# Recurrent token mixing, then a top-two expert feed-forward with residual

A Trainium2 kernel in raw Bass, and a series of changes to it. Each change is traced through the code, then its result is given.

The kernel runs an attention-like recurrence over eight chunks of 512 tokens, scatters each token's rows into per-expert regions in DRAM, and runs the expert network over 32 pair blocks of 256 rows and 7 single blocks of 128 rows. For each block the sync engine loads `slot_in[i]`, the tensor engine transposes it and does the matmuls from fp16 high and low parts, scalar and vector engines split and gate the results, and gpsimd computes gates and destinations and scatters the rows to `y_dram`. Buffers alternate by block parity `i`, and PSUM is divided into four two-bank tensors `bankA` to `bankD`. Counting semaphores order all of it: `slot_loaded`, `slot_t_ps`, `slot_lo_ready`, `y_ps`, `y_sb`, `meta_ready` and `y_scattered` each count blocks or DMA completions. A tail sums each token's two expert rows, multiplies by the recurrence output and adds `x`.

## The inputs

The reference program's inputs, by name, type and shape:

~~~text
L0_attn_x: float32 [8, 512, 256]
L0_attn_Wq: float32 [256, 256]
L0_attn_Wv: float32 [256, 256]
L0_attn_Wg: float32 [256, 256]
L0_attn_Wo: float32 [256, 256]
L0_attn_beta: float32 [16]
L0_attn_ln_g: float32 [256]
L0_attn_ln_b: float32 [256]
L0_ffn_router_weight: float32 [8, 256]
L0_ffn_w_in: float32 [8, 1024, 256]
L0_ffn_w_out: float32 [8, 256, 512]
L0_ffn_bias: float32 [256]
~~~

## The kernel

This version passes the check below. Parts that the changes do not touch are left out, as marked.

~~~python
from contextlib import ExitStack
import numpy as np
import concourse.bass as bass
from concourse import mybir
F32, F16, I32 = mybir.dt.float32, mybir.dt.float16, mybir.dt.int32
ALU, ACT, AX = mybir.AluOpType, mybir.ActivationFunctionType, mybir.AxisListType
P = 128
B, S, D = 8, 512, 256
T = B * S
NT = T // P
KD = D // P
TPC = S // P
CH = B
NH = 16
E, HID, TOPK = 8, 512, 2
KH = HID // P
BLOCK = 256
SB = BLOCK // P
PAIRS = TOPK * T // BLOCK
SINGLES = E - 1
BLOCKS = PAIRS + SINGLES
UNIT_ROWS = P
LIST = PAIRS + E
REGION = T + BLOCK
SLOTS = E * REGION + BLOCK
META = 4
ROW = D + META
EW = KD * 2 * HID + KH * D
W_CHUNKS = CH - 2
PIECES = 4
PIECE = E * EW // (W_CHUNKS * PIECES)
STAGES = 4
X_EARLY = 7
AHEAD = 4
GROUPS = 2
GT = NT // GROUPS
GC = CH // GROUPS
WSCALE = 16.0
EPS = 1e-5
MASKED = -3.0e38
ROWS_OUT = TOPK * T
NO_ROW = float(ROWS_OUT + 1)
N_SCATTERS = TOPK * NT
SCATTERS_FIRST = 14
SCATTERS_EACH = 8
def repeat(eng, peeled, end, stride, body):
    for i in range(0, peeled, stride):
        body(i)
    with eng.Fori(peeled, end - stride + 1, stride) as i:
        body(i)
def units(b):
    return SB if not isinstance(b, int) or b < PAIRS else 1
def scatters_before(b, i):
    if not isinstance(b, int):
        return b if i == 0 else b - 1
    return sum(units(a) for a in range(i, b, 2))
def build(nc, x, wq, wv, wg, wo, beta, ln_g, ln_b, router, w_exp, bias, out):
    ctx = ExitStack()
    with ctx:
        def sb(name, shape, dt=F32):
            return ctx.enter_context(nc.sbuf_tensor(name, shape, dt))
        def sem(name):
            return ctx.enter_context(nc.semaphore(name))
        slots_dram = nc.dram_tensor("slots_dram", (SLOTS, ROW), F32).ap()
        y_dram = nc.dram_tensor("y_dram", (ROWS_OUT, D), F32).ap()
# ... lines 66 to 74 left out
        WORK = 5 * KD * S + STAGES * PIECE
        work = sb("work", [P, WORK])
        at = [0]
        def part(raw, words):
            at[0] += words
            return raw[:, at[0] - words:at[0]]
        def recurrence_buffers(raw):
            n = KD * S
            return (part(raw, n).rearrange("p (m n) -> p m n", m=KD),
                    part(raw, n).rearrange("p (m n) -> p m n", m=KD),
                    part(raw, n // 2).bitcast(F16).rearrange("p (m n) -> p m n", m=KD),
                    part(raw, n // 2).bitcast(F16).rearrange("p (m n) -> p m n", m=KD))
# ... lines 87 to 89 left out
        early_buffers = recurrence_buffers(work)
        wst = part(work, STAGES * PIECE).rearrange("p (s n) -> p s n", s=STAGES)
        assert at[0] == WORK and X_EARLY * TPC * D == WORK - 2 * KD * S
        wat_st = work[:, 0:4 * KD * D].rearrange("p (a k d) -> p a k d", a=4, k=KD)
        at[0] = 0
        slot_in = [part(rows_raw, SB * ROW).rearrange("p (s r) -> p s r", r=ROW) for _ in range(2)]
        xT = [part(rows_raw, KD * BLOCK).bitcast(F16).rearrange("p (q n) -> p q n", q=2 * KD)
              for _ in range(2)]
        sil = [part(rows_raw, 2 * BLOCK).rearrange("p (m n) -> p m n", m=2) for _ in range(2)]
        g32 = [part(rows_raw, 2 * BLOCK).rearrange("p (m n) -> p m n", m=2) for _ in range(2)]
        g_hi = [part(rows_raw, KH * BLOCK // 2).bitcast(F16).rearrange("p (m n) -> p m n", m=KH)
                for _ in range(2)]
        g_lo = [part(rows_raw, KH * BLOCK // 2).bitcast(F16).rearrange("p (m n) -> p m n", m=KH)
                for _ in range(2)]
        ys = [part(rows_raw, SB * D).rearrange("p (s d) -> p s d", d=D) for _ in range(2)]
        half_bias = part(rows_raw, D)
        is_first, gate_c, dest_f = [[part(rows_raw, SB) for _ in range(2)] for _ in range(3)]
        dest = [part(rows_raw, SB).bitcast(I32) for _ in range(2)]
        one_in = part(rows_raw, SINGLES * META).rearrange("p (n r) -> p n r", r=META)
        one_first, one_gate, one_dest_f = [part(rows_raw, SINGLES) for _ in range(3)]
        one_dest = part(rows_raw, SINGLES).bitcast(I32)
        one_spare = part(rows_raw, SINGLES)
        assert at[0] <= NT * ROW
        at[0] = 0
        y_in = [part(w_raw, TPC * TOPK * D).rearrange("p (t c d) -> p t c d", t=TPC, c=TOPK)
                for _ in range(CH)]
        x_late = part(w_raw, (CH - X_EARLY) * TPC * D).rearrange("p (t d) -> p t d", d=D)
        assert at[0] <= E * EW
        res = [a[:, :, 0, :] for a in y_in]
        def x_of(c):
            return (x_early[:, c * TPC:(c + 1) * TPC, :] if c < X_EARLY else
                    x_late[:, (c - X_EARLY) * TPC:(c - X_EARLY + 1) * TPC, :])
        at[0] = (E - 3) * EW // 2
        def routing(shape, dims, dt=F32, words=None):
            a = part(w_raw, (words or int(np.prod(shape))))
            a = a.bitcast(dt) if dt is not F32 else a
            return a.rearrange(f"p ({' '.join(dims)}) -> p {' '.join(dims)}", **dict(zip(dims, shape)))
        by_tile, by_expert = ((NT, E), "te"), ((GROUPS, E, GT), "get")
# ... lines 128 to 165 left out
        bankA, bankB, bankC, bankD = [
            ctx.enter_context(nc.psum_tensor(f"bank{n}", [P, 2, 512], F32)) for n in "ABCD"]
        AB = [bankA, bankB]
# ... lines 169 to 172 left out
        def gt_ps(i):
            return AB[i][:, 0, :].rearrange("p (m n) -> p m n", m=KH)
        def flat(a):
            return a.rearrange("p m n -> p (m n)")
        first_slots_ps = bankB[:, 0, :].rearrange("p (k n) -> p k n", k=KD)
        def slots_ps_of(b, i):
            return first_slots_ps if isinstance(b, int) and b == 0 else slots_ps[i]
# ... lines 180 to 189 left out
        logits_done, route_step, chosen_ready, ranks_done = map(
            sem, ("logits_done", "route_step", "chosen_ready", "ranks_done"))
        tops_ready, th_ready, routed = map(sem, ("tops_ready", "th_ready", "routed"))
        blocks_ready, rows_scattered, pads_filled = map(
            sem, ("blocks_ready", "rows_scattered", "pads_filled"))
        v_ps, q_ps, g_ps, yt_ps, zt_ps, o_ps = map(
            sem, ("v_ps", "q_ps", "g_ps", "yt_ps", "zt_ps", "o_ps"))
        states_ready, prod_ready, ybn_done, y_var, y_rstd, z_ready = map(
            sem, ("states_ready", "prod_ready", "ybn_done", "y_var", "y_rstd", "z_ready"))
        w_ready, gate_ready, p_ready, p_hi_ready, p_lo_ready, s_ready = map(
            sem, ("w_ready", "gate_ready", "p_ready", "p_hi_ready", "p_lo_ready", "s_ready"))
        w_hi_ready, w_lo_ready = sem("w_hi_ready"), sem("w_lo_ready")
        x_early_loaded, x_late_loaded = sem("x_early_loaded"), sem("x_late_loaded")
        slot_loaded = [sem(f"slot_loaded{i}") for i in range(2)]
        slot_t_ps, slot_hi_ready, slot_lo_ready, h_ps, y_ps, y_sb = map(
            sem, ("slot_t_ps", "slot_hi_ready", "slot_lo_ready", "h_ps", "y_ps", "y_sb"))
        sil_ready, g_ready, g_hi_ready, g_split = map(
            sem, ("sil_ready", "g_ready", "g_hi_ready", "g_split"))
        one_h_ps, one_sil, one_g, one_gt_ps, one_g_hi, one_split = map(
            sem, ("one_h_ps", "one_sil", "one_g", "one_gt_ps", "one_g_hi", "one_split"))
        meta_ready, one_meta_loaded, one_meta_ready = map(
            sem, ("meta_ready", "one_meta_loaded", "one_meta_ready"))
        y_scattered = [sem(f"y_scattered{i}") for i in range(2)]
        y_loaded = [sem(f"y_loaded{c}") for c in range(CH)]
        moe_sum, moe_silu, gated, dve_added = map(
            sem, ("moe_sum", "moe_silu", "gated", "dve_added"))
        stored = sem("stored")
        x_v = x.rearrange("(t p) d -> p t d", p=P)
        out_v = out.rearrange("(t p) d -> p t d", p=P)
        y_v = y_dram.rearrange("(t p c) d -> p t c d", p=P, c=TOPK)
        slots_v = slots_dram.rearrange("(n p) r -> p n r", p=P)
        w_exp_v = w_exp.rearrange("p (n w) -> p n w", w=PIECE)
        block = ctx.enter_context(nc.Block())
        @block.sync
        def _(sp):
            def load_x(g):
                for i in range(2):
                    if not isinstance(g, int) or g >= 2:
                        sp.wait_ge(x_loaded[i], g * 8)
                    sp.dma_start(xst[:, bass.ds(g * TPC + i * TPC, TPC), :],
                                 x_v[:, bass.ds(g * TPC + i * TPC, TPC), :]).then_inc(x_loaded[i], 16)
            repeat(sp, 2, CH, 2, load_x)
            def load_w(c):
                for i in range(PIECES):
                    if not isinstance(c, int) or c * PIECES + i >= STAGES:
                        sp.wait_ge(w_lo_ready, c * PIECES + (i + 1 - STAGES))
                    sp.dma_start(wst[:, i % STAGES, :], w_exp_v[:, bass.ds(c * PIECES + i, 1), :].rearrange(
                        "p a w -> p (a w)")).then_inc(wst_loaded[i % STAGES], 16)
            for c in range(3):
                load_w(c)
            sp.wait_ge(blocks_ready, 1)
            no_tokens = fill32[:, :].unsqueeze(1).to_broadcast([P, SB, ROW])
            sp.dma_start(slots_v[:, E * REGION // P:, :], no_tokens).then_inc(pads_filled, 16)
            for e in range(E):
                row = sp.value_load(pad_row[0:1, e:e + 1], min_val=0, max_val=SLOTS - BLOCK)
                sp.dma_start(slots_dram[bass.ds(row, BLOCK), :].rearrange("(s p) r -> p s r", p=P),
                             no_tokens).then_inc(pads_filled, 16)
            with sp.Fori(3, W_CHUNKS) as c:
                load_w(c)
            sp.wait_ge(pads_filled, 16 * (E + 1))
            sp.wait_ge(rows_scattered, 16 * N_SCATTERS)
            def load_slots(b, i):
                if not isinstance(b, int) or b >= 2:
                    sp.wait_ge(slot_t_ps, b - 1)
                if not isinstance(b, int) or 2 <= b < PAIRS + 2:
                    sp.wait_ge(meta_ready, b - 1)
                row = sp.value_load(blk_row[0:1, bass.ds(b, 1)], min_val=0, max_val=E * REGION // P)
                sp.dma_start(slot_in[i][:, 0:units(b), :], slots_v[:, bass.ds(row, units(b)), :])\
                  .then_inc(slot_loaded[i], 16)
            def two(b):
                load_slots(b, 0)
                load_slots(b + 1, 1)
                for c in range(b - 2, min(b, X_EARLY)) if isinstance(b, int) and b >= 2 else ():
                    if c == 0:
                        sp.wait_ge(w_lo_ready, W_CHUNKS * PIECES)
                        sp.wait_ge(o_ps, CH)
                    tiles = slice(c * TPC, (c + 1) * TPC)
                    sp.dma_start(x_early[:, tiles, :], x_v[:, tiles, :]).then_inc(x_early_loaded, 16)
                if isinstance(b, int) and b == X_EARLY + 1:
                    for n in range(SINGLES):
                        row = sp.value_load(blk_row[0:1, PAIRS + n:PAIRS + n + 1], min_val=0,
                                            max_val=E * REGION // P)
                        sp.dma_start(one_in[:, n:n + 1, :], slots_v[:, bass.ds(row, 1), D:ROW])\
                          .then_inc(one_meta_loaded, 16)
            repeat(sp, X_EARLY + 3, PAIRS, 2, two)
            for b in range(PAIRS, BLOCKS):
                load_slots(b, b % 2)
            sp.wait_ge(y_ps, BLOCKS)
            sp.dma_start(x_late, x_v[:, X_EARLY * TPC:, :]).then_inc(x_late_loaded, 16)
            for i in range(2):
                sp.wait_ge(y_scattered[i], 16 * scatters_before(BLOCKS, i))
            for c in range(CH):
                sp.dma_start(y_in[c], y_v[:, c * TPC:(c + 1) * TPC, :, :]).then_inc(y_loaded[c], 16)
            for c in range(CH):
                sp.wait_ge(dve_added, c + 1)
                sp.dma_start(out_v[:, c * TPC:(c + 1) * TPC, :], res[c]).then_inc(stored, 16)
            sp.wait_ge(stored, 16 * CH)
        @block.gpsimd
        def _(pool):
            n = [0]
            def step(ins):
                n[0] += 1
                ins.then_inc(pool_step, 1)
                pool.wait_ge(pool_step, n[0])
            step(pool.memset(fill32[:, :], 0.0))
            step(pool.memset(fill32[:, D + META - 1:D + META], NO_ROW))
# ... lines 296 to 306 left out
            def rstd(i, var_ready, count, out_ready):
                pool.wait_ge(var_ready, count)
                pool.tensor_scalar(stat[i][:, 2, :], mv[i][:, :, 0], -1.0, None, ALU.mult)
                step(pool.tensor_scalar(stat[i][:, 0, :], mv[i][:, :, 1], EPS, None, ALU.add))
                step(pool.tensor_tensor(stat[i][:, 1, :], stat[i][:, 0, :], neg_half[:, :], ALU.pow))
                pool.tensor_tensor(stat[i][:, 2, :], stat[i][:, 2, :], stat[i][:, 1, :],
                                   ALU.mult).then_inc(out_ready, 1)
# ... lines 314 to 354 left out
            n_meta = n[0]
            def meta(b, i, first):
                pool.wait_ge(slot_loaded[i], b * 8 + 16 if i == 0 else b * 8 + 8)
                if not first:
                    pool.wait_ge(y_sb, b - 1)
                    pool.wait_ge(y_scattered[i], 16 * scatters_before(b, i))
                e_b = blk_e[:, bass.ds(b, 1)].to_broadcast([P, SB])
                pool.tensor_tensor(is_first[i][:, :], slot_in[i][:, :, D], e_b, ALU.subtract)\
                    .then_inc(pool_step, 1)
                pool.wait_ge(pool_step, b * 3 + n_meta + 1)
                pool.tensor_tensor(spare[:, i:i + 1], spare[:, 6:7], spare[:, 6:7], ALU.add)
                pool.tensor_scalar(is_first[i][:, :], is_first[i][:, :], 0.0, None, ALU.is_equal)\
                    .then_inc(pool_step, 1)
                pool.wait_ge(pool_step, b * 3 + n_meta + 2)
                pool.tensor_tensor(gate_c[i][:, :], slot_in[i][:, :, D + 1], is_first[i][:, :], ALU.mult)
                pool.tensor_tensor(dest_f[i][:, :], slot_in[i][:, :, D + 3], is_first[i][:, :], ALU.subtract)\
                    .then_inc(pool_step, 1)
                pool.wait_ge(pool_step, b * 3 + n_meta + 3)
                pool.tensor_tensor(gate_c[i][:, :], gate_c[i][:, :], slot_in[i][:, :, D + 2], ALU.add)
                pool.tensor_copy(dest[i][:, :], dest_f[i][:, :]).then_inc(meta_ready, 1)
            def meta_ones():
                pool.wait_ge(one_meta_loaded, 16 * SINGLES)
                before = n_meta + 3 * PAIRS
                pool.tensor_tensor(one_first, one_in[:, :, 0], blk_e[:, PAIRS:BLOCKS], ALU.subtract)\
                    .then_inc(pool_step, 1)
                pool.wait_ge(pool_step, before + 1)
                pool.tensor_scalar(one_first, one_first, 0.0, None, ALU.is_equal).then_inc(pool_step, 1)
                pool.wait_ge(pool_step, before + 2)
                pool.tensor_tensor(one_gate, one_in[:, :, 1], one_first, ALU.mult)
                pool.tensor_tensor(one_dest_f, one_in[:, :, 3], one_first, ALU.subtract)\
                    .then_inc(pool_step, 1)
                pool.wait_ge(pool_step, before + 3)
                pool.tensor_tensor(one_gate, one_gate, one_in[:, :, 2], ALU.add)
                pool.tensor_copy(one_dest, one_dest_f).then_inc(one_meta_ready, 1)
            def scatter_y(b, i):
                pool.wait_ge(y_sb, b + 1)
                ones = isinstance(b, int) and b >= PAIRS
                if not ones:
                    pool.wait_ge(meta_ready, b + 1)
                behind = one_spare[:, b - PAIRS:b - PAIRS + 1] if ones else spare[:, 2 + i:3 + i]
                pool.tensor_tensor(behind, spare[:, 6:7], spare[:, 6:7], ALU.add)
                for s in range(units(b)):
                    to = one_dest[:, b - PAIRS:b - PAIRS + 1] if ones else dest[i][:, s:s + 1]
                    pool.indirect_dma_start(
                        out=y_dram, out_offset=bass.IndirectOffsetOnAxis(to, 0),
                        in_=ys[i][:, s, :], in_offset=None,
                        bounds_check=ROWS_OUT - 1, oob_is_err=False).then_inc(y_scattered[i], 16)
            pool.wait_ge(rows_scattered, 16 * N_SCATTERS)
            meta(0, 0, True)
            meta(1, 1, True)
            scatter_y(0, 0)
            with pool.Fori(2, PAIRS - 1, 2) as b:
                meta(b, 0, False)
                scatter_y(b - 1, 1)
                meta(b + 1, 1, False)
                scatter_y(b, 0)
            meta_ones()
            scatter_y(PAIRS - 1, 1)
            pool.wait_ge(one_meta_ready, 1)
            for b in range(PAIRS, BLOCKS):
                scatter_y(b, b % 2)
        @block.scalar
        def _(act):
            act.dma_start(rt_st[:, :, :], router).then_inc(rt_loaded, 16)
            for n, a in enumerate((wq, wv, wg, wo)):
                act.dma_start(wat_st[:, n, :, :], a.rearrange("(k p) d -> p k d", p=P))\
                   .then_inc(wat_loaded, 16)
            for n, a in enumerate((beta, ln_g, ln_b)):
                act.dma_start(cols[:, n, :], a).then_inc(cols_loaded, 16)
            act.wait_ge(consts, 2)
            act.activation(spare[:, 3:4], spare[:, 2:3], ACT.Silu)
            act.wait_ge(rt_loaded, 16)
            act.activation(rt[:, :, 0, :], rt_st[:, :, :], ACT.Copy, scale=WSCALE).then_inc(rt_hi, 1)
            def norm_x(g):
                i = g % AHEAD
                act.wait_ge(x_rstd, g + 1)
                for j in range(g * TPC, (g + 1) * TPC):
                    last = act.activation(rows[:, j, 0:D], xst[:, j, :], ACT.Identity,
                                          bias=stat[i][:, 2, j % TPC:j % TPC + 1],
                                          scale=stat[i][:, 1, j % TPC:j % TPC + 1])
                last.then_inc(x_norm, 1)
            def high_xt(g, i):
                act.wait_ge(xt_ps, g + 1)
                act.activation(xnT[:, g, 0:KD, :], AB[i][:, :, :], ACT.Copy).then_inc(xt_hi_ready, 1)
            def route_gates(g):
                tiles = slice(g * GT, (g + 1) * GT)
                act.wait_ge(tops_ready, g + 1)
                act.activation(th[:, tiles], th[:, tiles], ACT.Tanh, scale=0.5 / WSCALE).then_inc(th_ready, 1)
# ... lines 443 to 456 left out
            def affine(c, buffers=early_buffers):
# ... lines 458 to 461 left out
                for m in range(KD):
                    act.activation(w[:, m, :], bankD[:, m, :], ACT.Identity, bias=cols[:, 2, m:m + 1],
                                   scale=cols[:, 1, m:m + 1]).then_inc(w_ready, 1)
            def split_p(c, buffers=early_buffers):
                _, w, p_hi, _ = buffers
                if not isinstance(c, int) or c >= 2:
                    act.wait_ge(o_ps, c - 1)
                for m in range(KD):
                    act.wait_ge(p_ready, KD * (c - 1) + m + 1)
                    act.activation(p_hi[:, m, :], w[:, m, :], ACT.Copy).then_inc(p_hi_ready, 1)
            def convert_w(c, i):
                act.wait_ge(wst_loaded[i % STAGES], c * (PIECES // STAGES * 16) + (i // STAGES * 16 + 16))
                act.activation(w_hi[:, bass.ds((c * PIECES + i) * PIECE, PIECE)], wst[:, i % STAGES, :],
                               ACT.Copy, scale=WSCALE).then_inc(w_hi_ready, 1)
            def keep_s(c):
                act.wait_ge(o_ps, c)
                act.activation(s_all[:, bass.ds(c * TPC - TPC, TPC), :].rearrange("p t d -> p (t d)"),
                               bankC[:, :, :].rearrange("p a b -> p (a b)"), ACT.Copy,
                               scale=1.0 / WSCALE).then_inc(s_ready, 1)
            def recur(c, convert=True, last=False):
                later = not isinstance(c, int) or c >= 1
                if later:
# ... lines 484 to 504 left out
            def high_slots(b, i, first):
# ... lines 506 to 511 left out
                act.activation(xT[i][:, 0:KD, 0:n], slots_ps_of(b, i)[:, :, 0:n], ACT.Copy)\
                   .then_inc(slot_hi_ready, 1)
            def half(b, i, j, before):
                n = units(b) * P
                act.wait_ge(h_ps, b * 2 + j + 1)
# ... lines 517 to 523 left out
                act.activation(g_hi[i][:, 2 * j:2 * j + 2, 0:n], g32[j][:, :, 0:n], ACT.Copy)\
                   .then_inc(g_hi_ready, 1)
            def halves(b, i, before, last=False):
                half(b, i, 0, before)
                if not last:
                    high_slots(b + 1, 1 - i, before == 0)
                half(b, i, 1, before)
            repeat(act, 1, W_CHUNKS, 1, recur)
            recur(CH - 2, convert=False)
            recur(CH - 1, convert=False, last=True)
            act.dma_start(half_bias, bias).then_inc(bias_loaded, 16)
            half(0, 0, 0, 0)
            affine(CH)
# ... lines 537 to 539 left out
            act.wait_ge(bias_loaded, 16)
            act.activation(half_bias, half_bias, ACT.Copy, scale=0.5).then_inc(bias_halved, 1)
            half(1, 1, 0, 1)
            keep_s(CH)
# ... lines 544 to 567 left out
        def _(dve):
            n = [0]
            def step(ins):
                n[0] += 1
                ins.then_inc(route_step, 1)
                dve.wait_ge(route_step, n[0])
# ... lines 574 to 587 left out
            def low_xt(g, i):
                dve.wait_ge(xt_hi_ready, g + 1)
                dve.tensor_tensor(xnT[:, g, KD:2 * KD, :], AB[i][:, :, :], xnT[:, g, 0:KD, :],
                                  ALU.subtract).then_inc(xt_lo_ready, 1)
            dve.wait_ge(consts, 2)
            stats_x(0)
            dve.wait_ge(rt_hi, 1)
            dve.scalar_tensor_tensor(rt[:, :, 1, :], rt_st[:, :, :], WSCALE, rt[:, :, 0, :],
                                     ALU.mult, ALU.subtract).then_inc(rt_split, 1)
            for g in range(1, AHEAD - 1):
                stats_x(g)
# ... lines 599 to 603 left out
                def by_token(a):
                    return a[:, tiles].unsqueeze(2).to_broadcast([P, GT, E])
# ... lines 606 to 622 left out
            def count(g):
                run_g, slot_g = run[:, g, :, :], slot_of[:, g, :, :]
                flat = "p e t -> p (e t)"
                dve.wait_ge(ranks_done, g + 1)
                step(dve.tensor_tensor_scan(run_g.rearrange(flat), seg[:, :, :].rearrange(flat),
                                            total_ps[:, g, :, :].rearrange(flat), 0.0, ALU.mult, ALU.add))
                step(dve.tensor_tensor(slot_g, run_g, rank_ps[:, g, :, :], ALU.add))
# ... lines 630 to 648 left out
            for g in range(CH):
# ... lines 650 to 652 left out
                if g == GC:
                    choose(0)
                    dve.wait_ge(wat_hi_ready, 1)
                    dve.scalar_tensor_tensor(wat_lo[:, :, :, :], wat_st, WSCALE, wat_hi[:, :, :, :],
                                             ALU.mult, ALU.subtract).then_inc(wat_lo_ready, 1)
                if g == GC + 1:
                    count(0)
# ... lines 660 to 678 left out
                def each_block(a):
                    return a.unsqueeze(1).to_broadcast(by_block)
                def each_expert(a):
                    return a.unsqueeze(2).to_broadcast(by_block)
# ... lines 683 to 718 left out
            dve.wait_ge(lam_ready, 1)
            def recur(c, convert=True):
                states, _, _, _ = early_buffers
                later = not isinstance(c, int) or c >= 1
# ... lines 723 to 732 left out
                for i in range(PIECES if convert else 0):
                    dve.wait_ge(w_hi_ready, (c - 1) * PIECES + (i + 1))
                    piece = bass.ds(((c - 1) * PIECES + i) * PIECE, PIECE)
                    dve.scalar_tensor_tensor(w_lo[:, piece], wst[:, i % STAGES, :], WSCALE, w_hi[:, piece],
                                             ALU.mult, ALU.subtract).then_inc(w_lo_ready, 1)
                dve.wait_ge(q_ps, c + 1)
                dve.wait_ge(states_ready, c + 1)
# ... lines 740 to 763 left out
            def times_gate(c):
                _, w, _, _ = early_buffers
                for m in range(KD):
                    dve.wait_ge(w_ready, KD * (c - 1) + m + 1)
                    if m == 0:
                        dve.wait_ge(gate_ready, c)
                    dve.tensor_tensor(w[:, m, :], w[:, m, :], gate[:, m, :], ALU.mult).then_inc(p_ready, 1)
            def low_p(c):
                _, w, p_hi, p_lo = early_buffers
                for m in range(KD):
                    dve.wait_ge(p_hi_ready, KD * (c - 1) + m + 1)
                    dve.tensor_tensor(p_lo[:, m, :], w[:, m, :], p_hi[:, m, :], ALU.subtract)\
                       .then_inc(p_lo_ready, 1)
# ... lines 777 to 782 left out
            def low_slots(b, i):
                dve.wait_ge(slot_hi_ready, b + 1)
                n = units(b) * P
                dve.tensor_tensor(xT[i][:, KD:2 * KD, 0:n], slots_ps_of(b, i)[:, :, 0:n],
                                  xT[i][:, 0:KD, 0:n], ALU.subtract).then_inc(slot_lo_ready, 1)
            def half(b, i, j):
                n = units(b) * P
                dve.wait_ge(sil_ready, b * 2 + j + 1)
                dve.scalar_tensor_tensor(g32[j][:, :, 0:n], sil[j][:, :, 0:n], 1.0 / WSCALE,
                                         AB[j][:, :, BLOCK:BLOCK + n],
                                         ALU.mult, ALU.mult).then_inc(g_ready, 1)
                dve.wait_ge(g_hi_ready, b * 2 + j + 1)
                dve.tensor_tensor(g_lo[i][:, 2 * j:2 * j + 2, 0:n], g32[j][:, :, 0:n],
                                  g_hi[i][:, 2 * j:2 * j + 2, 0:n], ALU.subtract).then_inc(g_split, 1)
            def gate_y(b, i, first):
                dve.wait_ge(y_ps, b + 1)
                ones = isinstance(b, int) and b >= PAIRS
                if ones:
                    dve.wait_ge(one_meta_ready, 1)
                else:
                    dve.wait_ge(meta_ready, b + 1)
                if not first:
                    dve.wait_ge(y_scattered[i], 16 * scatters_before(b, i))
                gates = one_gate[:, b - PAIRS:b - PAIRS + 1] if ones else gate_c[i]
                for s in range(units(b)):
                    last = dve.scalar_tensor_tensor(ys[i][:, s, :], bankC[:, i, s * D:s * D + D],
                                                    gates[:, s:s + 1], half_bias,
                                                    ALU.mult, ALU.add)
                last.then_inc(y_sb, 1)
            def halves(b, i, last=False):
                half(b, i, 0)
                if not last:
                    low_slots(b + 1, 1 - i)
                half(b, i, 1)
            low_slots(0, 0)
            half(0, 0, 0)
# ... lines 819 to 823 left out
            dve.wait_ge(bias_halved, 1)
            gate_y(0, 0, True)
            with dve.Fori(2, PAIRS - 3, 2) as b:
                halves(b, 0)
# ... lines 828 to 833 left out
            for n in range(SINGLES):
# ... lines 835 to 843 left out
                dve.wait_ge(one_g_hi, n + 1)
                dve.tensor_tensor(g_lo[i][:, :, 0:P], gt_ps(i), g_hi[i][:, :, 0:P], ALU.subtract)\
                   .then_inc(one_split, 1)
            gate_y(BLOCKS - 1, (BLOCKS - 1) % 2, False)
            def sum_y(c):
                dve.wait_ge(y_loaded[c], 16)
                dve.tensor_tensor(res[c], y_in[c][:, :, 0, :], y_in[c][:, :, 1, :], ALU.add)\
                   .then_inc(moe_sum, 1)
            def finish(c):
                dve.wait_ge(moe_silu, c + 1)
                dve.wait_ge(s_ready, CH)
                dve.tensor_tensor(res[c], res[c], s_all[:, c * TPC:(c + 1) * TPC, :], ALU.mult)\
                   .then_inc(gated, 1)
            def add_x(c):
                dve.wait_ge(gated, c + 1)
                dve.wait_ge(x_early_loaded, 16 * X_EARLY)
                dve.wait_ge(x_late_loaded, 16)
                dve.tensor_tensor(res[c], res[c], x_of(c), ALU.add).then_inc(dve_added, 1)
            sum_y(0)
            for c in range(CH):
                if c + 1 < CH:
                    sum_y(c + 1)
                finish(c)
                if c >= 1:
                    add_x(c - 1)
            add_x(CH - 1)
        @block.tensor
        def _(pe):
            def three(out_ap, pairs, hi_l, lo_l, hi_r, lo_r):
                todo = [(a(k), b(k)) for k in pairs for a, b in ((hi_l, hi_r), (hi_l, lo_r), (lo_l, hi_r))]
                for n, (lhsT, rhs) in enumerate(todo):
                    last = pe.matmul(out_ap, lhsT, rhs, start=(n == 0), stop=(n == len(todo) - 1))
                return last
# ... lines 877 to 895 left out
            def count_ranks(g):
                pe.wait_ge(chosen_ready, g + 1)
                chosen_g = chosen[:, g, :, :].rearrange("p e t -> p (e t)")
                pe.matmul(rank_ps[:, g, :, :].rearrange("p e t -> p (e t)"), not_before[:, :], chosen_g,
                          start=True, stop=True)
                pe.matmul(total_ps[:, g, :, :].rearrange("p e t -> p (e t)"), ones16[:, :], chosen_g,
                          start=True, stop=True).then_inc(ranks_done, 1)
            def project_half(bank, a, c, m):
                return three(bank[:, m, :], range(KD),
                             lambda k: wat_hi[:, a, k, m * P:m * P + P],
                             lambda k: wat_lo[:, a, k, m * P:m * P + P],
                             lambda k: xnT[:, bass.ds(c, 1), k, :].rearrange("p a n -> p (a n)"),
                             lambda k: xnT[:, bass.ds(c, 1), KD + k, :].rearrange("p a n -> p (a n)"))
            def project(bank, a, c):
                project_half(bank, a, c, 0)
                return project_half(bank, a, c, 1)
# ... lines 912 to 925 left out
            def transpose_z(c):
                pe.wait_ge(z_ready, c)
                for j in range(TPC):
                    for m in range(KD):
                        last = pe.transpose(bankD[:, m, j * P:j * P + P], z[:, j, m * P:m * P + P],
                                            ident32[:, :])
                last.then_inc(zt_ps, 1)
            def project_out(c):
                _, _, p_hi, p_lo = early_buffers
                pe.wait_ge(p_lo_ready, KD * c)
                for j in range(TPC):
                    last = three(bankC[:, j // 2, j % 2 * D:j % 2 * D + D], range(KD),
                                 lambda k: p_hi[:, k, j * P:j * P + P],
                                 lambda k: p_lo[:, k, j * P:j * P + P],
                                 lambda k: wat_hi[:, 3, k, :],
                                 lambda k: wat_lo[:, 3, k, :])
                last.then_inc(o_ps, 1)
            def recur(c, last=False):
# ... lines 944 to 955 left out
                if later:
                    pe.wait_ge(w_ready, KD * c)
                for j in range(TPC):
                    for m in range(KD):
# ... lines 960 to 971 left out
            recur(CH - 1, last=True)
            def weights_at(b):
                return pe.value_load(blk_off[0:1, bass.ds(b, 1)], min_val=0, max_val=(E - 1) * EW)
            def transpose_slots(b, i, first):
                pe.wait_ge(slot_loaded[i], b * 8 + 16 if i == 0 else b * 8 + 8)
                if not first:
                    pe.wait_ge(slot_lo_ready, b - 1)
                for k in range(KD):
                    for s in range(units(b)):
                        last = pe.transpose(slots_ps_of(b, i)[:, k, s * P:s * P + P],
                                            slot_in[i][:, s, k * P:k * P + P], ident32[:, :])
                last.then_inc(slot_t_ps, 1)
            def hidden(b, i, j, off, first):
                if not first:
                    pe.wait_ge(g_ready, b * 2 - 1 + j)
                for m in (2 * j, 2 * j + 1):
                    for half in range(2):
                        col = half * HID + m * P
                        last = three(AB[j][:, m % 2, half * BLOCK:half * BLOCK + units(b) * P], range(KD),
                                     lambda k: w_hi[:, bass.ds(off + (k * 2 * HID + col), P)],
                                     lambda k: w_lo[:, bass.ds(off + (k * 2 * HID + col), P)],
                                     lambda k: xT[i][:, k, 0:units(b) * P],
                                     lambda k: xT[i][:, KD + k, 0:units(b) * P])
                last.then_inc(h_ps, 1)
            def outputs(b, i, off, first):
                if isinstance(b, int) and b >= PAIRS:
                    pe.wait_ge(one_split, b - PAIRS + 1)
                else:
                    pe.wait_ge(g_split, b * 2 + 2)
                if first:
                    pe.wait_ge(s_ready, CH)
                else:
                    pe.wait_ge(y_sb, b - 1)
                for s in range(units(b)):
                    last = three(bankC[:, i, s * D:s * D + D], range(KH),
                                 lambda k: g_hi[i][:, k, s * P:s * P + P],
                                 lambda k: g_lo[i][:, k, s * P:s * P + P],
                                 lambda k: w_hi[:, bass.ds(off + (KD * 2 * HID + k * D), D)],
                                 lambda k: w_lo[:, bass.ds(off + (KD * 2 * HID + k * D), D)])
                last.then_inc(y_ps, 1)
            def one_block(b, i, last=False):
                off = weights_at(b)
                pe.wait_ge(slot_lo_ready, b + 1)
                hidden(b, i, 0, off, False)
                if not last:
                    transpose_slots(b + 1, 1 - i, False)
                hidden(b, i, 1, off, False)
                outputs(b - 1, 1 - i, weights_at(b - 1), False)
            def first_blocks():
                transpose_slots(0, 0, True)
                pe.wait_ge(w_lo_ready, W_CHUNKS * PIECES)
                off = weights_at(0)
                pe.wait_ge(slot_lo_ready, 1)
                hidden(0, 0, 0, off, True)
                transpose_z(CH)
                hidden(0, 0, 1, off, True)
                pe.wait_ge(w_ready, KD * CH)
                transpose_slots(1, 1, True)
                off = weights_at(1)
                pe.wait_ge(slot_lo_ready, 2)
                hidden(1, 1, 0, off, False)
                project_out(CH)
                transpose_slots(2, 0, False)
                hidden(1, 1, 1, off, False)
                outputs(0, 0, weights_at(0), True)
            first_blocks()
            with pe.Fori(2, PAIRS - 3, 2) as b:
                one_block(b, 0)
                one_block(b + 1, 1)
            for b in range(PAIRS - 2, PAIRS):
                one_block(b, b % 2)
            def row_hidden(n, i, off):
                if n < 2:
                    pe.wait_ge(g_ready, 2 * PAIRS - 1 + n)
                else:
                    pe.wait_ge(one_split, n - 1)
                for half in range(2):
                    last = three(AB[i][:, half, :], range(KD),
                                 lambda k: xT[i][:, k, 0:P],
                                 lambda k: xT[i][:, KD + k, 0:P],
                                 lambda k: w_hi[:, bass.ds(off + (k * 2 * HID + half * HID), HID)],
                                 lambda k: w_lo[:, bass.ds(off + (k * 2 * HID + half * HID), HID)])
                last.then_inc(one_h_ps, 1)
            def transpose_g(n, i):
                pe.wait_ge(one_g, n + 1)
                for k in range(KH):
                    last = pe.transpose(gt_ps(i)[:, k, :], flat(g32[i])[:, k * P:k * P + P], ident32[:, :])
                last.then_inc(one_gt_ps, 1)
            off_before, off = weights_at(PAIRS - 1), weights_at(PAIRS)
            for n in range(SINGLES):
                b, i = PAIRS + n, (PAIRS + n) % 2
                pe.wait_ge(slot_lo_ready, b + 1)
                row_hidden(n, i, off)
                outputs(b - 1, 1 - i, off_before, False)
                if n < SINGLES - 1:
                    transpose_slots(b + 1, 1 - i, False)
                off_before = off
                if n < SINGLES - 1:
                    off = weights_at(b + 1)
                transpose_g(n, i)
            outputs(BLOCKS - 1, (BLOCKS - 1) % 2, off_before, False)
_OUT_SHAPE = (B, S, D)
def kernel(L0_attn_x, L0_attn_Wq, L0_attn_Wv, L0_attn_Wg, L0_attn_Wo, L0_attn_beta, L0_attn_ln_g,
           L0_attn_ln_b, L0_ffn_router_weight, L0_ffn_w_in, L0_ffn_w_out, L0_ffn_bias):
    import concourse.bacc as bacc
    from concourse.bass_utils import run_bass_kernel_spmd
    def by_partition(a):
        return np.ascontiguousarray(a.reshape(KD, P, -1).transpose(1, 0, 2))
    def column(a):
        return np.ascontiguousarray(a.reshape(KD, P).T)
    w_in = np.asarray(L0_ffn_w_in).reshape(E, 2 * HID, KD, P).transpose(3, 0, 2, 1)
    w_out = np.asarray(L0_ffn_w_out).reshape(E, D, KH, P).transpose(3, 0, 2, 1)
    w_exp = np.concatenate([w_in.reshape(P, E, -1), w_out.reshape(P, E, -1)], axis=2).reshape(P, E * EW)
    arrays = {
        "x": np.asarray(L0_attn_x).reshape(T, D),
        "wq": np.asarray(L0_attn_Wq), "wv": np.asarray(L0_attn_Wv),
        "wg": np.asarray(L0_attn_Wg), "wo": np.asarray(L0_attn_Wo),
        "beta": column(np.repeat(np.asarray(L0_attn_beta), D // NH)),
        "ln_g": column(np.asarray(L0_attn_ln_g)), "ln_b": column(np.asarray(L0_attn_ln_b)),
        "router": by_partition(np.asarray(L0_ffn_router_weight).T),
        "w_exp": w_exp,
        "bias": np.broadcast_to(np.asarray(L0_ffn_bias), (P, D)),
    }
    arrays = {f"{k}_in": np.ascontiguousarray(v) for k, v in arrays.items()}
    nc = bacc.Bacc("TRN2", target_bir_lowering=False, num_devices=1)
    args = [nc.dram_tensor(k, v.shape, mybir.dt.from_np(v.dtype), kind="ExternalInput").ap()
            for k, v in arrays.items()]
    out = nc.dram_tensor("out", (T, D), F32, kind="ExternalOutput").ap()
    build(nc, *args, out)
    r = run_bass_kernel_spmd(nc, [arrays], core_ids=[0])
    return r.results[0]["out"].reshape(_OUT_SHAPE)
~~~

## The check

Each version is built for the chip and then run in the instruction-level simulator with its race detector on. The run must end, and the outputs must be finite and agree with the reference within bounds. A version can fail by a data race (a PSUM bank conflict among them), a semaphore race, a deadlock, NaN or inf, wrong values, a read of memory that it has not written, or a refusal by the build. The simulator fills memory that was never written with NaN and refuses most reads of bytes that still belong to an earlier tile.

## Change 1, to the kernel above

~~~diff
--- before.py
+++ after.py
@@ -1057,18 +1057,17 @@
                 for k in range(KH):
                     last = pe.transpose(gt_ps(i)[:, k, :], flat(g32[i])[:, k * P:k * P + P], ident32[:, :])
                 last.then_inc(one_gt_ps, 1)
-            off_before, off = weights_at(PAIRS - 1), weights_at(PAIRS)
+            off_before = weights_at(PAIRS - 1)
             for n in range(SINGLES):
                 b, i = PAIRS + n, (PAIRS + n) % 2
+                off = weights_at(b)
                 pe.wait_ge(slot_lo_ready, b + 1)
                 row_hidden(n, i, off)
                 outputs(b - 1, 1 - i, off_before, False)
                 if n < SINGLES - 1:
                     transpose_slots(b + 1, 1 - i, False)
+                transpose_g(n, i)
                 off_before = off
-                if n < SINGLES - 1:
-                    off = weights_at(b + 1)
-                transpose_g(n, i)
             outputs(BLOCKS - 1, (BLOCKS - 1) % 2, off_before, False)
 _OUT_SHAPE = (B, S, D)
 def kernel(L0_attn_x, L0_attn_Wq, L0_attn_Wv, L0_attn_Wg, L0_attn_Wo, L0_attn_beta, L0_attn_ln_g,
~~~

The tensor engine now loads each single block's weight offset at the top of its own iteration rather than at the end of the previous one, and calls `transpose_g` before `off_before = off`. Two things are to be checked: whether `row_hidden` and `outputs` receive the offsets of blocks `b` and `b - 1` respectively in every iteration, and whether `transpose_g` keeps its order against accesses to `AB[i]`.

`off_before = weights_at(PAIRS - 1)` reads block 31's entry of `blk_off` ahead of the loop. At n = 0, b = 32, `off = weights_at(b)` is block 32's; `row_hidden` takes it, and `outputs(b - 1, 1 - i, off_before, False)` takes 31's for block 31. `off_before = off` carries 32's into n = 1, where `off` is reloaded for block 33. The same step runs through n = 6, b = 38, so the `outputs` call after the loop finds 38's. Every offset belongs to its block.

`row_hidden` fills both banks of `AB[i]`, and `transpose_g` rewrites the first through `gt_ps(i)` behind `pe.wait_ge(one_g, n + 1)`. The assignment `off_before = off` emits no instruction, and the load that now follows `transpose_g` reads only `blk_off`. The next write of the same `AB[i]` is `row_hidden` of single n + 2, which waits for `one_split` to reach n + 1. The vector engine adds that count with the subtraction that reads `gt_ps(i)` for single n, so the accesses to `AB[i]` stay ordered.

Verdict: it passes the check.

Result: the version passed the check.

## Change 2, on top of change 1

~~~diff
--- before.py
+++ after.py
@@ -391,8 +391,7 @@
                 ones = isinstance(b, int) and b >= PAIRS
                 if not ones:
                     pool.wait_ge(meta_ready, b + 1)
-                behind = one_spare[:, b - PAIRS:b - PAIRS + 1] if ones else spare[:, 2 + i:3 + i]
-                pool.tensor_tensor(behind, spare[:, 6:7], spare[:, 6:7], ALU.add)
+                pool.tensor_tensor(spare[:, 2 + i:3 + i], spare[:, 6:7], spare[:, 6:7], ALU.add)
                 for s in range(units(b)):
                     to = one_dest[:, b - PAIRS:b - PAIRS + 1] if ones else dest[i][:, s:s + 1]
                     pool.indirect_dma_start(
~~~

In `scatter_y`, the small gpsimd addition before the scatters now writes `spare[:, 2 + i:3 + i]` for single blocks too, instead of a separate column of `one_spare` for each. Two things are to be checked: whether successive writes of one `spare` column are ordered by a wait when no `meta` call lies between them, and whether no other engine's access to those `spare` columns is still outstanding.

`scatter_y(PAIRS - 1, 1)` writes `spare[:, 3:4]` for block 31, after the last instruction of `meta_ones`. The wait `pool.wait_ge(one_meta_ready, 1)` that follows is met by that earlier `tensor_copy`, so it says nothing about the new write. `scatter_y(32, 0)` writes column 2, last written for block 30 and covered by the `pool_step` waits in `meta_ones`. `scatter_y(33, 1)` writes column 3 again. Between the two writes of column 3 stand only that wait and waits on `y_sb`. Through `gate_y(33)` the latter imply that block 31's scatter DMAs landed, but the addition itself increments no semaphore. The two writes are unordered, which the race detector refuses.

The scalar engine's `act.activation(spare[:, 3:4], spare[:, 2:3], ACT.Silu)` comes early in its strict FIFO, ahead of the `g_hi` copies that `outputs(0)` depends on, so it is long finished.

Only the checker's rule is broken: by the Trainium skill's GPSIMD Engine Reference each core serves the same 16 partitions of every instruction in turn, so on a chip the scratch column would suffer no harm.

Verdict: it fails with a data race.

Result: the version failed with a data race.

~~~text
RaceCondition: Single-core race (core 0)
WRITE(spare) without proper synchronization with prior op WRITE(spare) which is Pool instruction #478, but this WRITE is only synchronized with Pool instructions through #477.
Prior Instruction I-1225 :  PL TensorTensor wait:S[meta_ready]>=32 out=[dt.float32@spare_set+3:[[7, 128], [1, 1]]] in=[dt.float32@spare_set+6:[[7, 128], [1, 1]], dt.float32@spare_set+6:[[7, 128], [1, 1]]] op=AluOpType.add 
Current Instruction I-1239 :  PL TensorTensor wait:S[y_sb]>=34 out=[dt.float32@spare_set+3:[[7, 128], [1, 1]]] in=[dt.float32@spare_set+6:[[7, 128], [1, 1]], dt.float32@spare_set+6:[[7, 128], [1, 1]]] op=AluOpType.add 
~~~

## Change 3, on top of change 1

~~~diff
--- before.py
+++ after.py
@@ -408,11 +408,10 @@
                 scatter_y(b - 1, 1)
                 meta(b + 1, 1, False)
                 scatter_y(b, 0)
-            meta_ones()
-            scatter_y(PAIRS - 1, 1)
-            pool.wait_ge(one_meta_ready, 1)
             for b in range(PAIRS, BLOCKS):
-                scatter_y(b, b % 2)
+                meta(b, b % 2, False)
+                scatter_y(b - 1, (b - 1) % 2)
+            scatter_y(BLOCKS - 1, (BLOCKS - 1) % 2)
         @block.scalar
         def _(act):
             act.dma_start(rt_st[:, :, :], router).then_inc(rt_loaded, 16)
@@ -796,17 +795,12 @@
                                   g_hi[i][:, 2 * j:2 * j + 2, 0:n], ALU.subtract).then_inc(g_split, 1)
             def gate_y(b, i, first):
                 dve.wait_ge(y_ps, b + 1)
-                ones = isinstance(b, int) and b >= PAIRS
-                if ones:
-                    dve.wait_ge(one_meta_ready, 1)
-                else:
-                    dve.wait_ge(meta_ready, b + 1)
+                dve.wait_ge(meta_ready, b + 1)
                 if not first:
                     dve.wait_ge(y_scattered[i], 16 * scatters_before(b, i))
-                gates = one_gate[:, b - PAIRS:b - PAIRS + 1] if ones else gate_c[i]
                 for s in range(units(b)):
                     last = dve.scalar_tensor_tensor(ys[i][:, s, :], bankC[:, i, s * D:s * D + D],
-                                                    gates[:, s:s + 1], half_bias,
+                                                    gate_c[i][:, s:s + 1], half_bias,
                                                     ALU.mult, ALU.add)
                 last.then_inc(y_sb, 1)
             def halves(b, i, last=False):
~~~

The gpsimd engine now runs `meta` for each single block in place of `meta_ones`, and `gate_y` takes every gate from `gate_c` after a `meta_ready` wait. Two things are to be checked: whether the destination buffer that `scatter_y` reads for single blocks, `one_dest`, has been written by then, and whether `load_slots` overwrites `slot_in[i]` only after `meta` has read it.

`one_dest` is filled by `pool.tensor_copy(one_dest, one_dest_f)` inside `meta_ones`, and the call of `meta_ones` is gone. `meta(b)` fills `dest[i]`, but `scatter_y` still picks `one_dest[:, b - PAIRS:b - PAIRS + 1]` for blocks 32 to 38, so those scatters would use offsets that this version never computes. That is one fault. Gpsimd reaches it in `scatter_y(32, 0)`, behind `meta(32)`, `scatter_y(31)` and `meta(33)`, so anything wrong in `meta(32)` is met first.

`load_slots` keeps `if not isinstance(b, int) or 2 <= b < PAIRS + 2:` before its `meta_ready` wait, so block 34 waits only for `slot_t_ps` at 33. `one_block(31, 1)` issues that transpose, of block 32, before `outputs` for block 30. `meta(32)` needs `y_sb` at 31, which is `gate_y(30)`, after those outputs. Block 34's DMA into `slot_in[0]` is thus free to run while `meta(32)` has not read it. `meta(32)` waits for `slot_loaded[0]` at 272, the 17th even load, and block 34 is the 18th. Its first subtraction, on `slot_in[i][:, :, D]`, races with that load.

Verdict: it fails with a data race.

Result: the version failed with a data race.

~~~text
RaceCondition: Single-core race (core 0)
READ(rows_raw) without proper synchronization with prior op WRITE(rows_raw) that updates slot_loaded0 to 288, but this READ only waited on slot_loaded0 >= 272. The prior op is SDMA packets on HWDGE queue of SP (qSPDynamicHW) engines 0,1,2,3,4,5,6,7,8,9,10,11,12,13,14,15 (#89 on engine 0).
Prior Instruction I-650 :  SP DMACopy out=[dt.float32@rows_raw_set:[[8320, 128], [1, 260]], R64[SP_bcreg0_lo:SP_bcreg0_hi]] in=[dt.float32@slots_dram_set:R[SP_tmp_648][[260, 128], [1, 260]], R64[SP_bcreg0_lo:SP_bcreg0_hi]] queue=qSPDynamicHW mode=Copy oob_is_err=True cce_op=AluOpType.bypass single_packet=False ant_dge_precooked=True  update:S[slot_loaded0]+=16
[cut]
~~~
